# A change to a kernel

A Trainium2 kernel in raw Bass. Each change is traced through the code before it is run; then its result is given, and at the end why.

## The inputs

From the reference program:

~~~python
kernel_name = 'mk_decoder_postln_d4_seqx_r8_3918d8'
~~~

The reference program's inputs, by name, type and shape:

~~~text
x: float32 [8, 128, 256]
ctx_2048: float32 [8, 128, 256]
mask_BxS2_bk0: bool [8, 128]
L0_attn_w_qkv: float32 [3072, 256]
L0_attn_w_proj: float32 [256, 2048]
L0_xattn_Wq: float32 [512, 256]
L0_xattn_Wk: float32 [256, 64]
L0_xattn_Wv: float32 [256, 64]
L0_xattn_Wsk: float32 [256, 64]
L0_xattn_Wsv: float32 [256, 64]
L0_xattn_Wo: float32 [256, 256]
L0_ffn_weight: float32 [256, 256]
L0_ffn_lora_A: float32 [8, 16, 256]
L0_ffn_lora_B: float32 [8, 256, 16]
L0_ffn_router_w: float32 [8, 256]
L1_attn_Wq: float32 [256, 2048]
L1_attn_Wk: float32 [256, 2048]
L1_attn_Wv: float32 [256, 2048]
L1_attn_Wo: float32 [2048, 256]
L1_attn_lambda_init: float32 [16]
L1_xattn_gamma: float32 []
L1_ffn_gate_w: float32 [32, 256]
L1_ffn_Wg: float32 [32, 256, 96]
L1_ffn_Wu: float32 [32, 256, 96]
L1_ffn_Wd: float32 [32, 96, 256]
L1_ffn_cWg: float32 [16, 256, 128]
L1_ffn_cWu: float32 [16, 256, 128]
L1_ffn_cWd: float32 [16, 128, 256]
L2_attn_Wq: float32 [256, 256]
L2_attn_bq: float32 [256]
L2_attn_Wk: float32 [256, 256]
L2_attn_bk: float32 [256]
L2_attn_Wv: float32 [256, 256]
L2_attn_bv: float32 [256]
L2_attn_Wo: float32 [256, 256]
L2_attn_bo: float32 [256]
L2_xattn_w: float32 [256]
L2_xattn_u: float32 [256]
L2_ffn_Wg: float32 [16, 256]
L2_ffn_W1: float32 [16, 176, 256]
L2_ffn_W2: float32 [16, 256, 176]
L2_ffn_W3: float32 [16, 176, 256]
L2_ffn_W1s: float32 [352, 256]
L2_ffn_W2s: float32 [256, 352]
L2_ffn_W3s: float32 [352, 256]
L3_attn_in_proj_w: float32 [256, 1024]
L3_attn_conv_w: float32 [512, 1, 4]
L3_attn_conv_b: float32 [512]
L3_attn_x_proj_w: float32 [512, 160]
L3_attn_dt_proj_w: float32 [128, 512]
L3_attn_dt_proj_b: float32 [512]
L3_attn_out_proj_w: float32 [512, 256]
L3_attn_A_log: float32 [512, 16]
L3_attn_D_param: float32 [512]
L3_ffn_gate_w: float32 [8, 256]
L3_ffn_w1: float32 [8, 128, 256]
L3_ffn_w2: float32 [8, 256, 128]
L3_ffn_w3: float32 [8, 128, 256]
L3_ffn_sw1: float32 [128, 256]
L3_ffn_sw2: float32 [256, 128]
L3_ffn_sw3: float32 [128, 256]
~~~

## The kernel

This version passes the check below. Parts that the changes do not touch are left out, as marked.

~~~python
from collections import namedtuple
from contextlib import ExitStack
import numpy as np
import concourse.bass as bass
from concourse import mybir
F32 = mybir.dt.float32
F32R = mybir.dt.float32r
BF16 = mybir.dt.bfloat16
U16 = mybir.dt.uint16
U8 = mybir.dt.uint8
ALU = mybir.AluOpType
ACT = mybir.ActivationFunctionType
# ... lines 13 to 25 left out
CF = {}
CFN = 0
for _n, _w in (("id", 128), ("bm16", 8), ("cos", 128), ("sin", 128), ("lowq", 1), ("lowk", 1)):
    CF[_n] = (CFN, CFN + _w)
# ... lines 30 to 38 left out
def constants():
    p = np.arange(128)
    cf = np.zeros((128, CFN), np.float32)
    cf[:, CF["id"][0]:CF["id"][1]] = np.eye(128)
    cf[:, CF["bm16"][0]:CF["bm16"][1]] = 0.25 * (p[:, None] // 16 == np.arange(8)[None, :])
    d = p % 16
    j = (d % 8).astype(np.float32)
    theta = np.float32(10000.0) ** (np.float32(-2.0) * j / np.float32(16))
# ... lines 47 to 54 stand in the diff
    cb[:, CB["m0"][0]:CB["m0"][1]] = np.tile(m0, (1, 4))
    mc = np.where(p[:, None] >= p[None, :], 0.0, NEG)
    cb[:, CB["mc"][0]:CB["mc"][1]] = np.tile(mc, (1, 4))
# ... lines 58 to 61 left out
    for jb, segs in enumerate(WIN):
        for src, k0, n, col in segs:
            rel = (k0 + np.arange(n))[None, :] - (32 * jb + q)[:, None]
            ok = (rel <= 0) & (-rel < (64 if src else 32))
# ... lines 66 to 93 left out
        self.sem, self.base = sem, base
    def at(self, n):
        return self.sem, (self.base + n if n > 0 else 0)
class Engine:
    def __init__(self, e, sem):
        self.e, self.sem, self.n, self.seen = e, sem, 0, {}
    def wait_ge(self, sem, value):
        if value > self.seen.get(sem, 0):
            self.seen[sem] = value
            self.e.wait_ge(sem, value)
# ... lines 104 to 108 left out
    def mm(self, o, l, r, start, stop):
        return self.e.matmul(o, l, r, start=start, stop=stop, skip_group_check=True)
# ... lines 111 to 118 left out
    def st3(self, o, a, s, b, op0, op1):
        return self.e.scalar_tensor_tensor(out=o, in0=a, scalar=s, in1=b, op0=op0, op1=op1)
# ... lines 121 to 124 left out
def build(nc, A, out):
    with ExitStack() as ctx:
        def sb(name, shape, dt=F32):
            return ctx.enter_context(nc.sbuf_tensor(name, shape, dt))
        def sem(name):
            return ctx.enter_context(nc.semaphore(name))
        X = sb("X", [128, 8, 256])
        Y = sb("Y", [128, 8, 256])
        XT = sb("XT", [128, 2, 1024])
        CX = sb("CX", [128, 8, 256])
        CT = sb("CT", [128, 2, 1024])
        sm = sb("sm", [128, SMN])
        cf = sb("cf", [128, CFN])
# ... lines 138 to 152 left out
        banks = [ctx.enter_context(nc.psum_tensor(f"ps{i}", [128, 512], F32))[:, :] for i in range(8)]
# ... lines 154 to 170 left out
        def stage(**counts):
            made = {}
            for name, n in counts.items():
                if name not in sems:
                    sems[name], sent[name] = sem("s_" + name), 0
                made[name] = Signal(sems[name], sent[name])
                sent[name] += n
            return namedtuple("Stage", made)(**made)
# ... lines 179 to 191 stand in the diff
            return cf[:, CF[n][0]:CF[n][1]]
        def cbc(n):
            return cb[:, CB[n][0]:CB[n][1]]
        ident = cfc("id")
# ... lines 196 to 205 left out
        def four(i):
            return slice(512 * i, 512 * (i + 1))
        def tok(b):
            return slice(128 * b, 128 * (b + 1))
# ... lines 210 to 217 left out
        def loaded(k):
            return s_w[k % 3], 16 * (k // 3 + 1)
        Ends = namedtuple("Ends", "added aggr rstd normed xturned xt")
        N = {}
# ... lines 222 to 226 left out
        def need_xt(e, l, b):
            if l == 0:
                e.wait_ge(s_x, 16)
            else:
                e.wait_ge(*N[l - 1].xt.at(b + 1))
        def need_x(e, l, b):
            if l == 0:
                e.wait_ge(s_n, 16)
            else:
                e.wait_ge(*N[l - 1].normed.at(b + 1))
        def need_room(e, l):
            if l > 0:
                e.wait_ge(*N[l - 1].added.at(8))
        def dve_add(e, l, b, src, base=None, scalar=None):
            y = Y[:, b, :]
            need_x(e, l, b)
            if scalar is None:
                e.tt(y, src, X[:, b, :] if base is None else base, ALU.add).then_inc(N[l].added.sem, 1)
            else:
                e.st3(y, src, scalar, X[:, b, :], ALU.mult, ALU.add).then_inc(N[l].added.sem, 1)
            e.wait_ge(*N[l].added.at(b + 1))
            e.e.bn_stats(stt[:, b, :], y).then_inc(e.sem, e.up())
            e.settle()
            e.e.bn_aggr(mv[:, b, :], stt[:, b, :]).then_inc(N[l].aggr.sem, 1)
        def pool_rstd(e, l, b):
            e.wait_ge(*N[l].aggr.at(b + 1))
            e.ts(rs[:, b:b + 1], mv[:, b, 1:2], 1e-5, ALU.add).then_inc(e.sem, e.up())
            e.settle()
            e.tt(rs[:, b:b + 1], rs[:, b:b + 1], half[:, b:b + 1], ALU.pow).then_inc(N[l].rstd.sem, 1)
        def dve_norm(e, l, b):
            e.wait_ge(*N[l].rstd.at(b + 1))
            e.ts(X[:, b, :], Y[:, b, :], mv[:, b, 0:1], ALU.subtract, rs[:, b:b + 1], ALU.mult).then_inc(N[l].normed.sem, 1)
        def state_bank(l):
            return banks[7][:, 0:256]
        def need_state_bank(e, l, b):
            if b:
                e.wait_ge(*N[l].xt.at(b))
            elif l > 0 and l != 7:
                e.wait_ge(*N[l - 1].xt.at(8))
        def pe_turn_state(e, l, b):
            e.wait_ge(*N[l].normed.at(b + 1))
            need_state_bank(e, l, b)
            tp(e, state_bank(l)[:, 0:128], X[:, b, 0:128])
            tp(e, state_bank(l)[:, 128:256], X[:, b, 128:256]).then_inc(N[l].xturned.sem, 1)
        def act_copy_state(e, l, b):
            e.wait_ge(*N[l].xturned.at(b + 1))
            e.e.copy(XT[:, :, tok(b)], state_bank(l).rearrange("p (c n) -> p c n", c=2)).then_inc(N[l].xt.sem, 1)
        class Halves:
# ... lines 275 to 278 left out
            def act(self, e):
                need_room(e, self.l)
                for b in range(8):
                    need_xt(e, self.l, b)
                    e.e.copy(self.hi[:, :, tok(b)], XT[:, :, tok(b)]).then_inc(self.T.xh.sem, 1)
# ... lines 284 to 289 left out
        def dve_soft(e, bank, E, m, n, w, done):
            s3 = bank[:, 0:n * w].rearrange("p (n w) -> p n w", n=n)
            e3 = E[:, 0:n * w].rearrange("p (n w) -> p n w", n=n)
            e.red(m[:, 0:n], s3, ALU.max).then_inc(e.sem, e.up())
            e.settle()
            e.tt(e3, s3, m[:, 0:n].unsqueeze(2).broadcast_to([128, n, w]), ALU.subtract).then_inc(done.sem, 1)
        def pe_turn(e, E, T, n=4):
# ... lines 297 to 299 left out
        class GroupedAttention:
# ... lines 301 to 370 left out
            def pe_job(self, e, job):
# ... lines 372 to 380 left out
                elif job[0] == "v":
                    _, g, t0 = job
                    e.wait_ge(*loaded(first_chunk[self.l] + g // 2))
# ... lines 384 to 418 left out
            def pe(self, e):
# ... lines 420 to 422 left out
                for i in range(36):
                    if 0 <= i - 4:
                        j = i - 4
                        g, b = divmod(j, 4)
                        if b == 0 and g % 2 == 0:
                            for t0 in (0, 4):
                                e.wait_ge(*self.emptied["v", g, t0])
# ... lines 430 to 449 left out
            def dve_job(self, e, job):
                T, k = self.T, self.bank(job)
                if job[0] == "o":
# ... lines 453 to 460 left out
                    e.tt(Y[:, b, :], k[:, 0:256], X[:, b, :] if g == 0 else Y[:, b, :],
                         ALU.add).then_inc(T.taken_d.sem, 1)
                elif not self.by_act(job):
                    x, g, h, n = job
                    e.wait_ge(*T.worked.at(self.place[job] + 1))
                    to = self.q[g % 2][:, 1024 * h:1024 * (h + 1)] if x == "q" else self.k[g // 2 % 2]
                    e.e.tensor_copy(to[:, four(n)], k).then_inc(T.taken_d.sem, 1)
            def dve(self, e):
# ... lines 469 to 472 left out
                for i in range(36):
                    if 0 <= i - 2 < 32:
# ... lines 475 to 478 left out
                        e.red(r, self.E[j % 4].rearrange("p (h w) -> p h w", h=4), ALU.add).then_inc(e.sem, e.up())
# ... lines 480 to 492 left out
            def act_split(self, e, g):
                T = self.T
                for src, o, part in self.parts(g):
                    e.wait_ge(*loaded(first_chunk[self.l] + g // 2))
                    if g:
                        e.wait_ge(*T.worked.at(self.place[self.products(g - 1)[-1]] + 1))
                    e.e.copy(self.half(self.WH, o, 2 * src.shape[2]), src).then_inc(T.wh.sem, 1)
            def act_job(self, e, job):
# ... lines 501 to 504 left out
                if job[0] == "v":
                    _, g, t0 = job
                    e.e.copy(self.v[g // 2 % 2][:, 128 * t0:128 * (t0 + 4)], k).then_inc(T.taken_a.sem, 1)
                else:
                    x, g, h, n = job
                    to = self.q[g % 2][:, 1024 * h:1024 * (h + 1)]
                    e.e.copy(to[:, four(n)], k).then_inc(T.taken_a.sem, 1)
            def act(self, e):
# ... lines 513 to 517 left out
                for i in range(36):
                    if 0 <= i - 4:
# ... lines 520 to 524 left out
                        src = banks[4 + (2 * j + 1) % 3].rearrange("p (x h s c) -> p x h s c", x=2, h=2, s=8)
                        o3 = self.o[g % 2].rearrange("p (h n) -> p h n", h=2)
                        for h in range(2):
                            to = o3[:, h, :].rearrange("p (s m x c) -> p m x s c", s=8, m=4, x=2)[:, b]
# ... lines 529 to 531 left out
                    if 0 <= i - 3 < 32:
# ... lines 533 to 535 left out
                        e.e.copy(self.P[j % 2], banks[4 + 2 * j % 3]).then_inc(T.copied.sem, 1)
# ... lines 537 to 546 left out
            def pool(self, e):
                T = self.T
                def split(g):
                    for src, o, part in self.parts(g):
                        n = 2 * src.shape[2]
# ... lines 552 to 554 left out
                        e.tt(self.half(self.WL, o, n), src, self.half(self.WH, o, n), ALU.subtract).then_inc(T.wl.sem, 1)
                split(0)
                for i in range(34):
                    if 0 <= i - 2:
# ... lines 559 to 561 left out
                        e.tt(e3, e3, self.r[j % 3].unsqueeze(2).broadcast_to([128, 4, 128]),
                             ALU.mult).then_inc(T.scaled.sem, 1)
                    if i % 4 == 0 and i < 28:
                        split(i // 4 + 1)
# ... lines 566 to 571 stand in the diff
                room = Room((AR0, 11312))
                rounded = Room((R1, 12288))
                self.qt = room.ring(2, 1024)
                self.kt = room.ring(2, 1024)
                self.A, self.B = room.take(2048), room.take(2048)
                self.Y = Y[:, :, :].rearrange("p b n -> p (b n)")
                Qg, Kg = rounded.take(8 * 1024), rounded.take(4 * 1024)
                self.VP = room.ring(2, 8 * 4 * 36)
# ... lines 580 to 582 left out
                self.qt3 = [b.rearrange("p (c n) -> p c n", c=2) for b in self.qt]
                self.kt3 = [b.rearrange("p (c n) -> p c n", c=2) for b in self.kt]
                self.Q4 = Qg.rearrange("p (s k n) -> p s k n", s=2, n=128)
                self.K4 = Kg.rearrange("p (i s n) -> p i s n", i=2, s=2)
                W0 = W[:, self.k0 % 3, :]
                self.E = [W0[:, 2560 + 512 * i:3072 + 512 * i] for i in range(3)]
                self.P = [self.kt[0][:, four(i)] for i in range(2)]
                self.VT = [self.qt[0][:, 128 * i:128 * (i + 1)] for i in range(2)]
                self.OB = [self.qt[0][:, 256 * i:256 * (i + 1)] for i in (1, 2)]
                self.OU = [self.kt[1][:, four(i)] for i in range(2)]
# ... lines 593 to 599 stand in the diff
            def vp(self, b):
                return self.VP[b % 2].rearrange("p (g c j e) -> p g c j e", g=8, c=4, j=4)
            def pe(self, e):
# ... lines 603 to 630 stand in the diff
                        for c in range(2):
# ... lines 632 to 637 stand in the diff
                        j = i - 5
                        b, g = divmod(j, 8)
                        O = banks[(5, 1)[j // 4 % 2]]
# ... lines 641 to 644 left out
                        v4 = self.VP[b % 2].rearrange("p (g c e) -> p g c e", g=8, c=4)
# ... lines 646 to 648 left out
                    if 0 <= i - 3 < 64:
                        j = i - 3
                        e.wait_ge(*T.exped.at(j + 1))
# ... lines 652 to 669 stand in the diff
                            e.wait_ge(*N[l].added.at(b))
                        elif hf == 0:
                            e.wait_ge(*T.vcopied.at(2))
                        elif b < 6:
                            e.wait_ge(*T.vcopied.at(b + 3 if b + 3 <= 8 else 8))
                        e.wait_ge(*T.divided.at(2 * b + hf if hf else 0))
                        e.wait_ge(*T.lifted.at(2 * b + hf + 1))
                        for x in range(4):
                            t = tp(e, work[:, 36 * x:36 * (x + 1)], self.OU[hf][0:36, tok(x)])
                        t.then_inc(T.upright.sem, 1)
                    if t8 == 6 and 1 <= B <= 8:
                        b = B - 1
                        e.wait_ge(*T.divided.at(2 * b + 2))
                        for j in range(4):
                            t = tp(e, work[0:64, tok(j)], self.OB[b % 2][:, 64 * j:64 * (j + 1)])
                        t.then_inc(T.oturned.sem, 1)
                    if t8 == 0 and 2 <= B <= 9:
                        b = B - 2
                        e.wait_ge(*T.ocopied.at(b + 1))
                        for h in range(4):
                            t = e.mm(work[:, 0:256], self.AO[0:64, tok(h)], self.wo[0:64, h, :], h == 0, h == 3)
# ... lines 691 to 693 left out
            def dve(self, e):
                T, l = self.T, self.l
                for x in range(2):
# ... lines 697 to 718 stand in the diff
                    e.wait_ge(*T.valued.at(8 * (b - 1)))
                    for src, r0, n, c, p0, j in VPIECES:
                        t = e.e.tensor_copy(self.vp(b)[p0:p0 + n, :, c, j, 0:8],
                                            self.VT[b % 2][r0:r0 + n, 64 * src:64 * src + 64].rearrange("p (g d) -> p g d", g=8))
                    t.then_inc(T.vplaced.sem, 1)
                parts_k(0)
                parts_q(0, 0, self.B)
                parts_q(0, 1, self.Y)
                for i in range(77):
                    B, t8 = divmod(i, 8)
                    if (t8 == 3 or t8 == 6) and 1 <= B <= 8:
# ... lines 730 to 738 left out
                        for j in range(4):
                            t = e.tt(ob4[:, j], o4[:, :, j, 0:8], rc3[:, :, j].unsqueeze(2).broadcast_to([128, 4, 8]),
# ... lines 741 to 746 left out
                        dve_norm(e, l, B - 2)
                    if i >= 64:
# ... lines 749 to 760 stand in the diff
                    e.wait_ge(*T.scored.at(i + 1))
                    e.wait_ge(*T.turned.at(i - 2))
                    e.wait_ge(s_al, 16)
                    e.st3(E, banks[2 + i % 2], float(1.0 / np.sqrt(np.float32(8))), alibi[:, t8, :], ALU.mult,
                          ALU.add).then_inc(T.biased.sem, 1)
                    e.wait_ge(*T.biased.at(i + 1))
                    e.wait_ge(*T.exped.at(i - 2))
                    e.red(m[:, 0:1], E[:, 0:64], ALU.max, negate=True)
# ... lines 769 to 805 stand in the diff
                        e.wait_ge(*T.oturned.at(b + 1))
                        e.wait_ge(*T.wout.at(b))
                        a4 = self.AO.rearrange("p (h j q) -> p h j q", h=4, j=4)
                        k4 = banks[0][0:64, :].rearrange("p (j h q) -> p j h q", j=4, h=4)
                        for h in range(4):
                            t = e.e.copy(a4[0:64, h], k4[:, :, h, :])
                        t.then_inc(T.ocopied.sem, 1)
                    if 0 <= i - 3 < 64:
# ... lines 814 to 816 left out
                        e.e.copy(self.P[j % 2], banks[(4, 6)[j % 2]]).then_inc(T.copied.sem, 1)
                    if i < 64:
                        if i == 0 or (t8 == 5 and B < 7):
                            b = 0 if i == 0 else B + 1
# ... lines 821 to 832 stand in the diff
                            t = e.act(E[:, c0:c0 + n], E[:, c0:c0 + n], ACT.Exp, bias=m[:, j:j + 1])
                        t.then_inc(T.exped.sem, 1)
                    if t8 == 4 and 2 <= B <= 9:
                        act_copy_state(e, l, B - 2)
# ... lines 837 to 884 stand in the diff
                room = Room((AR0, 11312), (AR2, 5120))
                rounded = Room((R2, 7168))
# ... lines 887 to 895 left out
                self.T = T = stage(xh=8, xs=8, wh=24, wl=24, worked=160, taken_a=64, taken_d=88, scored=64, softed=64,
# ... lines 897 to 942 left out
            def pe_job(self, e, job):
# ... lines 944 to 952 left out
                elif job[0] == "v":
                    _, g, t0 = job
                    e.wait_ge(*T.wl.at(3 * g + 3))
                    e.wait_ge(*T.xs.at(t0 + 2))
# ... lines 957 to 1021 left out
            def dve_job(self, e, job):
                T, k = self.T, self.bank(job)
                if job[0] == "o":
# ... lines 1025 to 1032 left out
                    e.tt(Y[:, b, :], k[:, 0:256], X[:, b, :] if g == 0 else Y[:, b, :],
                         ALU.add).then_inc(T.taken_d.sem, 1)
                elif not self.by_act(job):
                    x, g, h, n = job
                    e.wait_ge(*T.worked.at(self.place[job] + 1))
                    to = (self.q if x == "q" else self.k)[g % 2][:, 1024 * h:1024 * (h + 1)]
                    e.e.tensor_copy(to[:, four(n)], k).then_inc(T.taken_d.sem, 1)
            def dve(self, e):
# ... lines 1041 to 1043 left out
                e.ts(self.lam, self.lam, 1.0, ALU.add).then_inc(e.sem, e.up())
# ... lines 1045 to 1051 left out
                for i in range(70):
# ... lines 1053 to 1056 left out
                    if 0 <= i - 3 < 64:
# ... lines 1058 to 1060 left out
                        e.tt(E[:, 0:256], E[:, 0:256], E[:, 256:512], ALU.add).then_inc(T.joined.sem, 1)
                    if 0 <= i - 2 < 64:
# ... lines 1063 to 1067 left out
                        e.red(r, self.E[j % 5].rearrange("p (h w) -> p h w", h=4), ALU.add).then_inc(e.sem, e.up())
# ... lines 1069 to 1081 left out
            def act_split(self, e, g):
                T = self.T
                for i, src in enumerate(self.parts(g)):
                    e.wait_ge(*loaded(first_chunk[self.l] + g // 2))
                    if g:
                        e.wait_ge(*T.worked.at(self.place[self.products(g - 1)[-1]] + 1))
                    e.e.copy(self.part(self.WH, i), src).then_inc(T.wh.sem, 1)
            def act_job(self, e, job):
# ... lines 1090 to 1093 left out
                if job[0] == "v":
                    _, g, t0 = job
                    e.e.copy(self.v[g % 2][:, 256 * t0:256 * (t0 + 2)], k).then_inc(T.taken_a.sem, 1)
                else:
                    x, g, h, n = job
                    to = (self.q if x == "q" else self.k)[g % 2][:, 1024 * h:1024 * (h + 1)]
                    e.e.copy(to[:, four(n)], k).then_inc(T.taken_a.sem, 1)
            def act(self, e):
# ... lines 1102 to 1108 left out
                for i in range(70):
                    if 0 <= i - 5 < 64:
# ... lines 1111 to 1113 left out
                        e.e.copy(self.o[j % 2], banks[4 + (2 * j + 1) % 3][:, 0:256]).then_inc(T.gathered.sem, 1)
                    if 0 <= i - 4 < 64:
# ... lines 1116 to 1118 left out
                        e.e.copy(self.P[j % 2], banks[4 + 2 * j % 3][:, 0:256]).then_inc(T.copied.sem, 1)
# ... lines 1120 to 1130 left out
            def pool(self, e):
                T = self.T
                def split(g):
                    for i, src in enumerate(self.parts(g)):
# ... lines 1135 to 1137 left out
                        e.tt(self.part(self.WL, i), src, self.part(self.WH, i), ALU.subtract).then_inc(T.wl.sem, 1)
# ... lines 1139 to 1150 left out
        class Routing:
# ... lines 1152 to 1174 left out
            def dve_top(self, e, src):
                E, k = self.E, self.k
                e.e.tensor_copy(self.pad[:, :, 0:E], src).then_inc(e.sem, e.up())
# ... lines 1178 to 1189 left out
            def dve_less_max(self, e, done):
                e.red(self.m, self.lg, ALU.max).then_inc(e.sem, e.up())
                e.settle()
                e.tt(self.ex, self.lg, self.m.unsqueeze(2).broadcast_to([128, 8, self.E]), ALU.subtract).then_inc(done.sem, 1)
# ... lines 1194 to 1196 left out
            def dve_share(self, e, s):
                e.red(s, self.ex, ALU.add).then_inc(e.sem, e.up())
# ... lines 1199 to 1201 left out
                e.tt(self.ex, self.ex, s.unsqueeze(2).broadcast_to([128, 8, self.E]), ALU.mult).then_inc(e.sem, e.up())
# ... lines 1203 to 1206 left out
        class Lora:
# ... lines 1208 to 1218 left out
            def pe(self, e):
                T, l = self.T, self.l
                e.wait_ge(*loaded(first_chunk[l]))
                self.R.pe(e, self.wr, T.logits)
                for i in range(11):
                    b = i - 2
                    if 0 <= b < 8:
# ... lines 1226 to 1229 left out
                        if b >= 2:
                            e.wait_ge(*N[l].added.at(b - 1))
# ... lines 1232 to 1235 left out
                    if i < 8:
# ... lines 1237 to 1239 left out
                        e.mm(k, XT[:, 1, tok(i)], self.wa[:, 1, :], False, True).then_inc(T.ranked.sem, 1)
# ... lines 1241 to 1265 left out
            def act(self, e):
                T, l = self.T, self.l
                self.R.act_exp(e, T.lessmax, T.lexped)
                for i in range(11):
                    if 0 <= i - 2 < 8:
# ... lines 1271 to 1273 left out
                        e.e.copy(self.at[b % 2], banks[3][:, 0:128]).then_inc(T.copied.sem, 1)
# ... lines 1275 to 1279 left out
        class ColumnAttention:
# ... lines 1281 to 1290 left out
            def pe(self, e):
                T, l = self.T, self.l
                need_room(e, l)
                for i in range(71):
# ... lines 1295 to 1314 left out
                    if i < 64:
# ... lines 1316 to 1320 left out
                        e.mm(banks[i % 3], X[:, b, tok(qc)], self.KB[b % 2][:, four(hp)], True, True).then_inc(T.scored.sem, 1)
# ... lines 1322 to 1329 left out
            def dve(self, e):
                T, l = self.T, self.l
                need_room(e, l)
                for i in range(71):
                    b = i // 8 - 1
                    if i % 8 == 4 and i >= 12:
# ... lines 1336 to 1343 left out
                        e.tt(ox.rearrange("p (n d) -> p n d", n=16), o3[:, :, 0:16],
                             rc.unsqueeze(2).broadcast_to([128, 16, 16]), ALU.mult).then_inc(T.divided.sem, 1)
# ... lines 1346 to 1354 left out
            def act(self, e):
                T, l = self.T, self.l
                e.wait_ge(*T.ones.at(1))
                for c in range(2):
                    e.e.copy(self.v4[:, c, :, 0:16], CT[:, c, :].rearrange("p (b d) -> p b d", d=16)).then_inc(T.vplaced.sem, 1)
                for i in range(71):
                    if 0 <= i - 2 < 64:
# ... lines 1362 to 1364 left out
                        e.e.copy(self.P[j % 3], banks[3 + j % 2]).then_inc(T.copied.sem, 1)
# ... lines 1366 to 1370 left out
            def pool(self, e):
# ... lines 1372 to 1374 left out
                for b in range(8):
                    e.wait_ge(s_y, 32)
                    e.wait_ge(*T.scored.at(8 * (b - 1)))
                    e.tt(self.KB[b % 2].rearrange("p (h n) -> p h n", h=8), CX[:, b, :].unsqueeze(1).broadcast_to([128, 8, 256]),
                         cfc("bm16").unsqueeze(2).broadcast_to([128, 8, 256]), ALU.mult).then_inc(T.keyed.sem, 1)
# ... lines 1380 to 1392 left out
        class Experts:
            LAG = 2
            def __init__(self, l, units, free, turn, entries, scaled_in):
# ... lines 1396 to 1403 left out
                c2 = 2 * count
# ... lines 1405 to 1485 left out
            def pe(self, e):
                T, c2 = self.T, 2 * self.count
# ... lines 1488 to 1547 left out
            def dve_run(self, e):
                T, c2 = self.T, 2 * self.count
# ... lines 1550 to 1591 left out
            def act_run(self, e):
                T, c2 = self.T, 2 * self.count
# ... lines 1594 to 1703 left out
        class RotaryAttention:
# ... lines 1705 to 1884 left out
            def pool(self, e):
# ... lines 1886 to 1894 left out
                def keys(m):
                    b, c = divmod(m, 2)
                    e.wait_ge(*T.roped.at(4 * (b // 4) + 4))
                    e.wait_ge(*T.scored.at(2 * m - 6))
                    e.tt(self.KB[m % 4].rearrange("p (h n) -> p h n", h=8),
                         self.k3[:, c, tok(b)].unsqueeze(1).broadcast_to([128, 8, 128]),
                         cfc("bm16").unsqueeze(2).broadcast_to([128, 8, 128]), ALU.mult).then_inc(T.keyed.sem, 1)
# ... lines 1902 to 2032 left out
        class Mamba:
# ... lines 2034 to 2218 left out
            def dve_squares(self, e, b):
                T, rm, sq = self.T, self.rm[b], self.sq[b]
# ... lines 2221 to 2593 left out
        wkv = WeightedKeyValues(7)
# ... lines 2595 to 2597 left out
        at, place = 0, {}
# ... lines 2599 to 2670 left out
def pack(inputs):
    I = {k: np.asarray(v) for k, v in inputs.items()}
# ... lines 2673 to 2677 left out
    if 0 in LAYERS:
        wq, wp = I["L0_attn_w_qkv"], I["L0_attn_w_proj"]
# ... lines 2680 to 2747 left out
    cf, cb, al, sel = constants()
# ... lines 2749 to 2759 left out
def kernel(**inputs):
# ... lines 2761 to 2763 left out
    arrays, A = {}, {}
    for name, a in pack(inputs).items():
        arrays[f"in_{name}"] = a
        A[name] = nc.dram_tensor(f"in_{name}", a.shape, mybir.dt.from_np(a.dtype), kind="ExternalInput").ap()
# ... lines 2768 to 2771 left out
~~~

## The check

Each version is built for the chip and then run in the instruction-level simulator with its race detector on. The run must end, and the outputs must be finite and agree with the reference within bounds. A version can fail by a data race, a semaphore race, a deadlock, NaN or inf, wrong values, a read of memory that it has not written, or a refusal by the build. The simulator fills memory that was never written with NaN and refuses most reads of bytes that still belong to an earlier tile. The race detector takes semaphore waits and drains, with what follows from them, as order. Queue order serves between TensorE's matmuls and transposes, except in the row-tile case below; on another engine it does not order a compute instruction's write after an earlier compute instruction's read, whatever the distance. It also counts as data races, when nothing orders them, two engines on one PSUM bank and 32-partition quadrant, reads included; two matmuls from different row tiles of one tiling mode into one bank and quadrant; and two Pool instructions in which different Q7 cores both read or both write the same 16 partitions, the cores being counted from each operand's start partition. A wait on an engine's compute instruction covers its earlier compute instructions. Most reads of SBUF or PSUM bytes last written under another tensor's name are refused, padding included.

## Change 1, to the kernel above

~~~diff
--- before.py
+++ after.py
@@ -47,8 +47,8 @@
     ang = (np.arange(1, 129, dtype=np.float32)[None, :] * theta[:, None].astype(np.float32)).astype(np.float32)
     cf[:, CF["cos"][0]:CF["cos"][1]] = np.cos(ang)
     cf[:, CF["sin"][0]:CF["sin"][1]] = np.sin(ang) * np.where(d < 8, -1.0, 1.0)[:, None]
-    cf[:, CF["lowq"][0]] = -1.0 * (p % 32 // 8 == 2)
-    cf[:, CF["lowk"][0]] = -1.0 * (p % 32 // 8 == 1)
+    cf[:, CF["lowq"][0]] = -1.0 * (p % 32 % 3 == 2)
+    cf[:, CF["lowk"][0]] = -1.0 * (p % 32 % 3 == 1)
     cb = np.zeros((128, CBN), np.float32)
     cb[:, CB["idb"][0]:CB["idb"][1]] = np.eye(128)
     m0 = np.where(p[:, None] % 16 == p[None, :] % 16, 0.0, NEG)
@@ -179,13 +179,13 @@
         s_own = {n: sem("s_own_" + n) for n in ("pe", "dve", "act", "pool", "sp")}
         s_x, s_c, s_n, s_y, s_al, s_sel, s_m, s_out = (sem("s_" + n) for n in ("x", "c", "n", "y", "al", "sel", "m", "out"))
         s_w = [sem(f"s_w{i}") for i in range(3)]
-        s_q = [sem(f"s_q{i}") for i in range(2)]
-        s_k = [sem(f"s_k{i}") for i in range(2)]
-        s_b = [sem(f"s_b{i}") for i in range(2)]
+        s_q = [sem(f"s_q{i}") for i in range(6)]
+        s_k = [sem(f"s_k{i}") for i in range(3)]
+        s_b = [sem(f"s_b{i}") for i in range(3)]
         s_sh, s_table = [sem(f"s_sh{i}") for i in range(3)], sem("s_table")
-        sq = nc.dram_tensor("sq", (2, 2, 16, 3, 8, 512), F32).ap()
+        sq = nc.dram_tensor("sq", (2, 2, 16, 8, 3, 512), F32).ap()
         shd = nc.dram_tensor("shd", (48, 1024), F32).ap()
-        sk = nc.dram_tensor("sk", (2, 2, 8, 3, 8, 512), F32).ap()
+        sk = nc.dram_tensor("sk", (2, 2, 8, 8, 3, 512), F32).ap()
         def smc(n):
             return sm[:, SM[n][0]:SM[n][1]]
         def cfc(n):
@@ -566,6 +566,7 @@
                 for b in range(8):
                     pool_rstd(e, self.l, b)
         class WindowAttention:
+            PARTS = ((0, 0, 128), (0, 128, 512), (1, 0, 512))
             def __init__(self, l):
                 self.l = l
                 self.k0 = first_chunk[l]
@@ -593,7 +594,7 @@
                 self.wq = W0[:, 0:1024].rearrange("p (c n) -> p c n", c=4)
                 self.wkv = W0[:, 1024:1536].rearrange("p (i c n) -> p i c n", i=4, c=2)
                 self.wo = W0[:, 1536:2560].rearrange("p (h n) -> p h n", h=4)
-                self.T = stage(zeroed=5, padded=2, wproj=8, qcopied=4, kcopied=4, phi=6, plo=6, vproj=8, vcopied=8,
+                self.T = stage(zeroed=2, wproj=12, qcopied=6, kcopied=6, phi=9, plo=9, vproj=8, vcopied=8,
                                vplaced=8, scored=64, biased=64, maxed=64, exped=64, turned=64, copied=64, valued=64,
                                lifted=16, upright=16, divided=16, oturned=8, ocopied=8, wout=8)
                 released[self.k0] = self.T.wout.at(8)
@@ -603,28 +604,47 @@
                 T, l = self.T, self.l
                 work = banks[0]
                 need_room(e, l)
-                for n in range(2):
-                    e.wait_ge(*loaded(self.k0))
-                    e.wait_ge(s_y, 32)
-                    for b in range(4 * n, 4 * n + 4):
+                e.wait_ge(*loaded(self.k0))
+                e.wait_ge(s_y, 32)
+                def queries(p, s, k):
+                    n, t0, t1 = self.PARTS[p]
+                    for c in range(4):
+                        t = e.mm(k[:, 0:t1 - t0], self.wq[:, c, tok(s)],
+                                 (CT if c < 2 else XT)[:, c % 2, 512 * n + t0:512 * n + t1], c == 0, c == 3)
+                    t.then_inc(T.wproj.sem, 1)
+                def keys(p, i, k):
+                    n, t0, t1 = self.PARTS[p]
+                    src = XT if i == 0 else CT
+                    for c in range(2):
+                        t = e.mm(k[0:64, 0:t1 - t0], self.wkv[:, 2 * i, c, :], src[:, c, 512 * n + t0:512 * n + t1], c == 0,
+                                 c == 1)
+                    t.then_inc(T.wproj.sem, 1)
+                for p in range(2):
+                    for b in range(1) if p == 0 else range(1, 4):
                         need_xt(e, l, b)
-                    for c2 in range(2):
-                        e.wait_ge(*T.kcopied.at(2 * n))
-                        e.wait_ge(*T.qcopied.at(2 * n + c2))
-                        for c in range(4):
-                            t = e.mm(work, self.wq[:, c, tok(c2)], (CT if c < 2 else XT)[:, c % 2, four(n)], c == 0, c == 3)
-                        t.then_inc(T.wproj.sem, 1)
+                    for s in range(2):
+                        queries(p, s, banks[4 * p + s])
                     for i in range(2):
-                        e.wait_ge(*T.qcopied.at(2 * n + 2))
-                        e.wait_ge(*T.kcopied.at(2 * n + i))
-                        src = XT if i == 0 else CT
-                        e.mm(work[0:64, :], self.wkv[:, 2 * i, 0, :], src[:, 0, four(n)], True, False)
-                        e.mm(work[0:64, :], self.wkv[:, 2 * i, 1, :], src[:, 1, four(n)], False,
-                             True).then_inc(T.wproj.sem, 1)
+                        if p == i == 1:
+                            need_xt(e, l, 7)
+                        keys(p, i, banks[4 * p + 2 + i])
+                def last_part(x):
+                    if x == 0:
+                        e.wait_ge(*T.vcopied.at(1))
+                        for b in range(4, 8):
+                            need_xt(e, l, b)
+                    e.wait_ge(*T.qcopied.at(4 + min(x, 2)))
+                    e.wait_ge(*T.kcopied.at(4 + max(x - 2, 0)))
+                    if x < 2:
+                        queries(2, x, work)
+                    else:
+                        keys(2, x - 2, work)
                 def vals(b):
-                    if b < 2:
-                        e.wait_ge(*T.kcopied.at(4))
-                        e.wait_ge(*T.vcopied.at(b))
+                    if b == 0:
+                        e.wait_ge(*T.qcopied.at(1))
+                    elif b == 1:
+                        e.wait_ge(*T.kcopied.at(6))
+                        e.wait_ge(*T.vcopied.at(1))
                     else:
                         e.wait_ge(*T.divided.at(2 * (b - 2) + 1))
                     for i, src in ((0, XT), (1, CT)):
@@ -632,6 +652,7 @@
                             t = e.mm(work[:, 64 * i:64 * (i + 1)], src[:, c, tok(b)], self.wkv[:, 2 * i + 1, c, :], c == 0,
                                      c == 1)
                     t.then_inc(T.vproj.sem, 1)
+                vals(0)
                 for i in range(77):
                     B, t8 = divmod(i, 8)
                     if 0 <= i - 5 < 64:
@@ -652,18 +673,20 @@
                         e.wait_ge(*T.copied.at(j - 1))
                         pe_turn(e, self.E[j % 3], banks[(4, 6)[j % 2]]).then_inc(T.turned.sem, 1)
                     if i < 64:
-                        if i == 0:
-                            vals(0)
                         if t8 == 5 and B < 7:
                             vals(B + 1)
                         r, s = 32 * (t8 % 4), t8 // 4
                         k = banks[2 + i % 2]
                         e.wait_ge(*T.biased.at(i - 1))
-                        e.wait_ge(*T.plo.at(3 if B < 4 else 6))
+                        e.wait_ge(*T.kcopied.at(4))
+                        e.wait_ge(*T.qcopied.at(4))
+                        e.wait_ge(*T.plo.at(3 if B == 0 else 6 if B < 4 else 9))
                         for j, mems, k0, n, col in SCORES:
                             t = e.mm(k[:, col:col + mems * n], self.Q4[r:r + 24, s, 4 * B + j, :],
                                      self.K4[r:r + 24, 0:mems, s, 128 * B + k0:128 * B + k0 + n], True, True)
                         t.then_inc(T.scored.sem, 1)
+                        if i < 4:
+                            last_part(i)
                     if (t8 == 2 or t8 == 5) and 1 <= B <= 8:
                         b, hf = B - 1, int(t8 == 5)
                         if hf == 0 and b:
@@ -697,22 +720,30 @@
                     e.wait_ge(*T.zeroed.at(x + 1))
                     for _, _, n, c, p0, j in VPIECES:
                         e.e.memset(self.vp(x)[p0:p0 + n, :, c, j, 8:9], 1.0).then_inc(e.sem, e.up())
-                for n in range(2):
+                def copy_keys(p, i):
+                    n, t0, t1 = self.PARTS[p]
+                    k = banks[4 * p + 2 + i] if p < 2 else banks[0]
+                    e.wait_ge(*T.wproj.at(4 * p + 3 + i))
+                    e.e.tensor_copy(self.kt3[n][0:64, 1 - i, t0:t1], k[0:64, 0:t1 - t0]).then_inc(T.kcopied.sem, 1)
+                def parts_k(p):
+                    n, t0, t1 = self.PARTS[p]
+                    s4 = self.A.rearrange("p (i s n) -> p i s n", i=2, s=2)[:, :, :, t0:t1]
+                    to = self.K4[:, :, :, 512 * n + t0:512 * n + t1]
+                    e.wait_ge(*T.phi.at(3 * p + 1))
                     for i in range(2):
-                        e.wait_ge(*T.wproj.at(4 * n + 3 + i))
-                        e.e.tensor_copy(self.kt3[n][0:64, 1 - i, :], banks[0][0:64, :]).then_inc(T.kcopied.sem, 1)
-                def parts_k(n):
-                    s4 = self.A.rearrange("p (i s n) -> p i s n", i=2, s=2)
-                    to = self.K4[:, :, :, four(n)]
-                    e.wait_ge(*T.phi.at(3 * n + 1))
-                    e.st3(to, to, cfc("lowk"), s4, ALU.mult, ALU.add).then_inc(T.plo.sem, 1)
-                def parts_q(n, s, sg):
-                    src = sg.rearrange("p (h k q) -> p h k q", h=4, q=32)
-                    to = self.Q4[:, s, 16 * n:16 * n + 16, :].rearrange("p k (h q) -> p h k q", h=4)
-                    e.wait_ge(*T.phi.at(3 * n + s + 2))
+                        t = e.st3(to[:, i], to[:, i], cfc("lowk"), s4[:, i], ALU.mult, ALU.add)
+                    t.then_inc(T.plo.sem, 1)
+                def parts_q(p, s, sg):
+                    n, t0, t1 = self.PARTS[p]
+                    src = sg.rearrange("p (h k q) -> p h k q", h=4, q=32)[:, :, t0 // 32:t1 // 32]
+                    to = self.Q4[:, s, 16 * n + t0 // 32:16 * n + t1 // 32, :].rearrange("p k (h q) -> p h k q", h=4)
+                    e.wait_ge(*T.phi.at(3 * p + s + 2))
                     for h in range(4):
                         t = e.st3(to[:, h], to[:, h], cfc("lowq"), src[:, h], ALU.mult, ALU.add)
                     t.then_inc(T.plo.sem, 1)
+                for p in range(2):
+                    for i in range(2):
+                        copy_keys(p, i)
                 def place_values(b):
                     e.settle()
                     e.wait_ge(*T.vcopied.at(b + 1))
@@ -749,12 +780,20 @@
                         continue
                     if i == 0:
                         place_values(0)
-                    if i == 8:
+                    if i == 2:
+                        copy_keys(2, 0)
                         parts_k(1)
-                    if i == 10:
+                    if i == 3:
+                        copy_keys(2, 1)
                         parts_q(1, 0, self.B)
+                    if i == 4:
+                        parts_q(1, 1, self.Y)
+                    if i == 12:
+                        parts_k(2)
+                    if i == 14:
+                        parts_q(2, 0, self.B)
                     if i == 22:
-                        parts_q(1, 1, self.A)
+                        parts_q(2, 1, self.A)
                     if t8 == 5 and B < 7:
                         place_values(B + 1)
                     E, m = self.E[i % 3], self.m[i % 3]
@@ -769,37 +808,84 @@
                     e.red(m[:, 1:2], E[:, 64:192], ALU.max, negate=True)
                     e.red(m[:, 2:4], E[:, 192:512].rearrange("p (j w) -> p j w", j=2), ALU.max,
                           negate=True).then_inc(T.maxed.sem, 1)
+            def act_queries(self, e, p, s):
+                T = self.T
+                n, t0, t1 = self.PARTS[p]
+                e.wait_ge(*T.wproj.at(4 * p + s + 1))
+                k = banks[4 * p + s] if p < 2 else banks[0]
+                e.e.copy(self.qt3[n][:, s, t0:t1], k[:, 0:t1 - t0]).then_inc(T.qcopied.sem, 1)
+            def act_parts_k(self, e, p):
+                n, t0, t1 = self.PARTS[p]
+                e.wait_ge(s_k[p], 128)
+                for i in range(2):
+                    t = e.e.copy(self.K4[:, i, :, 512 * n + t0:512 * n + t1],
+                                 self.A.rearrange("p (i s n) -> p i s n", i=2, s=2)[:, i, :, t0:t1])
+                t.then_inc(self.T.phi.sem, 1)
+            def act_parts_q(self, e, p, s, sg):
+                n, t0, t1 = self.PARTS[p]
+                e.wait_ge(s_q[2 * p + s], 64)
+                e.e.copy(self.Q4[:, s, 16 * n + t0 // 32:16 * n + t1 // 32, :].rearrange("p k (h q) -> p h k q", h=4),
+                         sg.rearrange("p (h k q) -> p h k q", h=4, q=32)[:, :, t0 // 32:t1 // 32]).then_inc(self.T.phi.sem, 1)
+            def send_q(self, e, p, s):
+                n, t0, t1 = self.PARTS[p]
+                e.wait_ge(*self.T.qcopied.at(2 * p + s + 1))
+                e.e.dma_start(sq[n, s].rearrange("g d v n -> (g d) v n")[:, :, t0:t1],
+                              self.qt3[n][:, s, t0:t1].unsqueeze(1).broadcast_to([128, 3, t1 - t0])).then_inc(s_b[p], 16)
+            def send_k(self, e, p, i):
+                n, t0, t1 = self.PARTS[p]
+                e.wait_ge(*self.T.kcopied.at(2 * p + 2))
+                e.e.dma_start(sk[n, i].rearrange("g d v n -> (g d) v n")[:, :, t0:t1],
+                              self.kt3[n][0:64, i, t0:t1].unsqueeze(1).broadcast_to([64, 3, t1 - t0])).then_inc(s_b[p], 16)
+            def bring_q(self, e, p, s, sg):
+                n, t0, t1 = self.PARTS[p]
+                s3 = sg.rearrange("p (h n) -> p h n", h=4)[:, :, t0:t1]
+                for r in range(4):
+                    src = sq[n, s].rearrange("(r h) d v n -> r (d v) h n", r=4)[r][:, :, t0:t1]
+                    e.e.dma_start(s3[32 * r:32 * r + 24], src).then_inc(s_q[2 * p + s], 16)
+            def bring_k(self, e, p):
+                n, t0, t1 = self.PARTS[p]
+                s4 = self.A.rearrange("p (i s n) -> p i s n", i=2, s=2)[:, :, :, t0:t1]
+                for r in range(4):
+                    for i in range(2):
+                        src = sk[n, i].rearrange("(s r) d v n -> r (d v) s n", s=2)[r][:, :, t0:t1]
+                        e.e.dma_start(s4[32 * r:32 * r + 24, i], src).then_inc(s_k[p], 16)
+            def act_late(self, e, i):
+                if i < 2:
+                    self.act_queries(e, 2, i)
+                if i == 2:
+                    self.act_parts_k(e, 1)
+                if i == 3:
+                    self.act_parts_q(e, 1, 0, self.B)
+                if i == 4:
+                    self.act_parts_q(e, 1, 1, self.Y)
+                if i == 12:
+                    self.act_parts_k(e, 2)
+                if i == 14:
+                    self.act_parts_q(e, 2, 0, self.B)
+                if i == 22:
+                    self.act_parts_q(e, 2, 1, self.A)
             def act(self, e):
                 T, l = self.T, self.l
                 need_room(e, l)
-                for n in range(2):
-                    for c2 in range(2):
-                        e.wait_ge(*T.wproj.at(4 * n + c2 + 1))
-                        e.e.copy(self.qt3[n][:, c2, :], banks[0]).then_inc(T.qcopied.sem, 1)
-                def parts_k(n):
-                    e.wait_ge(s_k[n], 128)
-                    e.e.copy(self.K4[:, :, :, four(n)],
-                             self.A.rearrange("p (i s n) -> p i s n", i=2, s=2)).then_inc(T.phi.sem, 1)
-                def parts_q(n, s, sg):
-                    e.wait_ge(s_q[s], 64 * (n + 1))
-                    e.e.copy(self.Q4[:, s, 16 * n:16 * n + 16, :].rearrange("p k (h q) -> p h k q", h=4),
-                             sg.rearrange("p (h k q) -> p h k q", h=4, q=32)).then_inc(T.phi.sem, 1)
-                e.wait_ge(s_b[0], 192)
-                e.wait_ge(*T.zeroed.at(5))
-                s3 = self.Y.rearrange("p (h n) -> p h n", h=4)
-                for r in range(4):
-                    e.e.dma_start(s3[32 * r:32 * r + 24],
-                                  sq[0, 1].rearrange("(r h) v d n -> r (v d) h n", r=4)[r]).then_inc(s_q[1], 16)
-                parts_k(0)
-                parts_q(0, 0, self.B)
-                parts_q(0, 1, self.Y)
+                self.act_queries(e, 0, 0)
+                self.act_queries(e, 0, 1)
+                self.send_q(e, 0, 1)
+                e.wait_ge(s_b[0], 64)
+                e.wait_ge(*N[l - 1].normed.at(8))
+                self.bring_q(e, 0, 1, self.Y)
+                self.act_queries(e, 1, 0)
+                self.act_queries(e, 1, 1)
+                self.act_parts_k(e, 0)
+                self.act_parts_q(e, 0, 0, self.B)
+                self.act_parts_q(e, 0, 1, self.Y)
+                e.wait_ge(s_b[1], 64)
                 for i in range(77):
                     B, t8 = divmod(i, 8)
                     if (t8 == 2 or t8 == 5) and 1 <= B <= 8:
                         b, hf = B - 1, int(t8 == 5)
                         e.wait_ge(*T.valued.at(8 * b + 4 * hf + 4))
                         e.wait_ge(*T.upright.at(2 * b + hf - 1))
-                        e.wait_ge(s_b[1], 192)
+                        e.wait_ge(s_b[2], 64)
                         e.e.copy(self.OU[hf][0:36, :], banks[(5, 1)[hf]][0:36, :]).then_inc(T.lifted.sem, 1)
                     if t8 == 7 and 1 <= B <= 8:
                         b = B - 1
@@ -821,12 +907,7 @@
                             e.wait_ge(*T.vproj.at(b + 1))
                             e.wait_ge(*T.vplaced.at(b - 1))
                             e.e.copy(self.VT[b % 2], banks[0][:, 0:128]).then_inc(T.vcopied.sem, 1)
-                        if i == 8:
-                            parts_k(1)
-                        if i == 10:
-                            parts_q(1, 0, self.B)
-                        if i == 22:
-                            parts_q(1, 1, self.A)
+                        self.act_late(e, i)
                         E, m = self.E[i % 3], self.m[i % 3]
                         e.wait_ge(*T.maxed.at(i + 1))
                         for j, (c0, n) in enumerate(SEG):
@@ -837,48 +918,38 @@
             def pool(self, e):
                 T = self.T
                 need_room(e, self.l)
-                for x in self.VP + [self.A, self.B, self.Y]:
-                    if x is self.Y:
-                        e.wait_ge(*N[self.l - 1].normed.at(8))
+                for x in self.VP:
                     e.e.memset(x, 0.0).then_inc(T.zeroed.sem, 1)
                 for b in range(8):
                     pool_rstd(e, self.l, b)
             def sp(self, e):
                 T = self.T
-                def bring_k(n):
-                    e.wait_ge(*T.kcopied.at(2 * n + 2))
-                    for i in range(2):
-                        for v in range(3):
-                            e.e.dma_start(sk[n, i, :, v], self.kt3[n][0:64, i, :]).then_inc(s_b[n], 16)
-                    e.wait_ge(s_b[n], 96)
-                    e.wait_ge(*T.zeroed.at(5))
-                    e.wait_ge(*T.plo.at(n))
-                    s4 = self.A.rearrange("p (i s n) -> p i s n", i=2, s=2)
-                    for r in range(4):
-                        for i in range(2):
-                            e.e.dma_start(s4[32 * r:32 * r + 24, i],
-                                          sk[n, i].rearrange("(s r) v d n -> r (v d) s n", s=2)[r]).then_inc(s_k[n], 16)
-                def send_q(n):
-                    e.wait_ge(*T.qcopied.at(2 * n + 2))
-                    for s in range(2):
-                        for v in range(3):
-                            e.e.dma_start(sq[n, s, :, v], self.qt3[n][:, s, :]).then_inc(s_b[n], 16)
-                    e.wait_ge(s_b[n], 192)
-                def bring_q(n, s, sg):
-                    s3 = sg.rearrange("p (h n) -> p h n", h=4)
-                    for r in range(4):
-                        e.e.dma_start(s3[32 * r:32 * r + 24],
-                                      sq[n, s].rearrange("(r h) v d n -> r (v d) h n", r=4)[r]).then_inc(s_q[s], 16)
-                bring_k(0)
-                send_q(0)
-                bring_q(0, 0, self.B)
-                bring_k(1)
-                send_q(1)
-                e.wait_ge(*T.plo.at(2))
-                bring_q(1, 0, self.B)
-                e.wait_ge(*T.plo.at(4))
-                e.wait_ge(s_q[1], 64)
-                bring_q(1, 1, self.A)
+                need_room(e, self.l)
+                self.send_q(e, 0, 0)
+                self.send_k(e, 0, 0)
+                self.send_k(e, 0, 1)
+                e.wait_ge(s_b[0], 64)
+                self.bring_k(e, 0)
+                self.bring_q(e, 0, 0, self.B)
+                for s in range(2):
+                    self.send_q(e, 1, s)
+                for i in range(2):
+                    self.send_k(e, 1, i)
+                e.wait_ge(s_b[1], 64)
+                e.wait_ge(*N[self.l - 1].normed.at(8))
+                self.bring_k(e, 1)
+                self.bring_q(e, 1, 0, self.B)
+                self.bring_q(e, 1, 1, self.Y)
+                for s in range(2):
+                    self.send_q(e, 2, s)
+                for i in range(2):
+                    self.send_k(e, 2, i)
+                e.wait_ge(s_b[2], 64)
+                e.wait_ge(*T.plo.at(5))
+                self.bring_k(e, 2)
+                self.bring_q(e, 2, 0, self.B)
+                e.wait_ge(*T.plo.at(7))
+                self.bring_q(e, 2, 1, self.A)
         class DifferenceAttention:
             def __init__(self, l):
                 self.l = l
~~~

### Trace

1. The diff, hunk by hunk:
 - `lowq`/`lowk`: the row test goes from `p % 32 // 8` to `p % 32 % 3`.
 - Semaphores: `s_q` 2 to 6, `s_k` and `s_b` 2 to 3. DRAM `sq`, `sk` swap their 3 and 8 axes.
 - `PARTS`: (n, t0, t1) = (0,0,128), (0,128,512), (1,0,512).
 - `stage`: zeroed 2, wproj 12, qcopied/kcopied 6, phi/plo 9; `padded` goes.
 - PE: parts 0 and 1 projected into banks 0-3 and 4-7, part 2 through bank 0 at i = 0..3; `vals(0)` moves before the loop; new waits before scores.
 - DVE: `copy_keys`, `parts_k`, `parts_q` per part, at i = 2, 3, 4, 12, 14, 22.
 - ACT: copies per part, DMAs for q(0,1), `act_late`.
 - Pool: no memset of `A`, `B`, `Y`.
 - SP: send and bring per part; broadcast sources.

2. Do masks and layout agree? `sq[n, s]` is now (g, d, v, n). The send views it as `(g d) v n`, [128, 3, t1-t0], matching the source broadcast over 3. The bring takes `r (d v) h n`: 24 rows of stride 512, row = 3d + v, so v = row % 3. The old row was 8v + d, v = row // 8. `p % 32 % 3 == 2` still selects v = 2 for q and v = 1 for k. Q and K use the same row order, so the 24-row contraction pairs the same terms. Only destination elements may not repeat; the Trainium skill allows a DMA source to repeat. Legal and consistent.

3. Counts. PE wproj: part 0 gives 1-4, part 1 gives 5-8, `last_part(0..3)` gives 9-12. ACT waits `4 * p + s + 1`: 1, 2, 5, 6, 9, 10. DVE waits `4 * p + 3 + i`: 3, 4, 7, 8, 11, 12. `s_b[p]` gets two q sends and two k sends, 4 x 16 = 64. `s_k[p]` gets 8 x 16 = 128, `s_q[2p+s]` gets 64. Every wait asks for a full total, so increments of several DMAs or of two queues cannot meet it early. phi and plo run k0, q00, q01, k1, q10, q11, k2, q20, q21 = 1..9 on both engines, matching `3 * p + 1` and `3 * p + s + 2`.

4. PSUM at the start. Could the previous layer still hold a bank? `need_room` waits its eight adds. Bank 7 is the state bank, read by ACT after the adds; `keys(1, 1)` writes it and `if p == i == 1: need_xt(e, l, 7)` waits xt.at(8). The previous layer's last uses of banks 1-6 lie in omitted lines; their output adds are what is waited for. XT is read for part 0 after b = 0, for part 1 after b = 1..3, for part 2 after b = 4..7.

5. Bank 0 onwards. `vals(0)` waits qcopied.at(1), the ACT read of q(0,0). `last_part(0)` waits vcopied.at(1); x = 1 waits qcopied 5; x = 2 qcopied 6; x = 3 kcopied 5; `vals(1)` at i = 5 waits kcopied 6. Banks 2 and 3 are scored after kcopied 4, banks 4, 6, 5, 1 are used by PE after that same qcopied 4/kcopied 4 wait. No open pair there.

6. Is there a cycle? ACT before the loop waits s_b[0], s_k[0], s_q[0], s_q[1], s_b[1]. These need SP, the first eight projections and the DVE copies, which precede DVE's `parts_k(0)`. PE's eight projections wait on no copy of this layer. At i = 0 PE scores after plo 3, then waits vcopied 1, which ACT gives from the already issued `vals(0)`. ACT i = 0 takes wproj 9. PE i = 2 needs biased 1 and qcopied 6 (ACT i = 1, needing maxed 1 before it and wproj 10). DVE i = 2 takes wproj 11, then waits phi 4, which ACT gives at i = 2 before its maxed wait. DVE i = 3 takes wproj 12, which PE issues after kcopied 5 from DVE i = 2; PE's turn at i = 3 needs exped 1 only. SP waits plo 5 (DVE i = 3) and plo 7 (DVE i = 12); ACT i = 22 waits s_q[5], sent after plo 7. PE i = 32 waits plo 9, DVE i = 22. It runs through.

7. Staging reuse. `bring_k(1)` writes A columns 128:512 of each 512 block while ACT and DVE may read 0:128: disjoint bytes; B alike. `bring_k(2)` overwrites all after plo 5, covering k1 and q10 (each plo follows its phi, so ACT's reads too). `bring_q(2, 1, self.A)` follows plo 7. Y: q01 uses columns 0:128, q11 128:512, both brought after `normed.at(8)`. The first `dve_add` writes Y near i = 16, behind wout, and PE at i = 8 waits plo 6, so the Y reads are ordered.

8. DMA sources overwritten. `VT` and `OB` lie in qt[0], `P` in kt[0]; ACT waits s_b[1] = 64 before the loop, and s_b[0] = 64 earlier. DVE writes OB much later, behind ACT's work. `OU` lies in kt[1]; ACT waits s_b[2] = 64 before writing it.

9. Score readiness. B = 0 reads Q4 slots 0..3 and K4 tokens 0:128, written by part 0: plo 3. B = 1..3 use slots 4..15, plo 6. B = 4..7 plo 9. Slots `16 * n + t0 // 32` give 0..3, 4..15, 16..31. Correct.

10. The removed memsets. Brings write rows 32r..32r+23; ACT and DVE still process all 128 partitions, so rows 24-31 of A, B and Y are read unfilled. For Y the previous layer wrote all rows and normed is waited. A is AR0 columns 4096:6144 and B 6144:8192 of the shared arena; whether earlier layers wrote those rows stands in omitted lines. The layer is not the first (`N[l - 1]`). Results land in rows 24-31 of Q4 and K4, which matmuls skip (`r:r + 24`), so stale finite values do no harm. If never written, this read would be refused. The ordering of such old writes rests on `need_room`.

11. Operand legality: ACT and DVE read PSUM, none of it goes to Pool; each output is at most 512 fp32 wide, one bank. The `to[:, i]` split keeps [128, 2, n] on all tensor operands. VP is still cleared, and DVE waits zeroed x + 1 with two increments.

12. Weighing: no race, cycle or count error is found. The riskiest new access is the read of rows 24-31 of A and B without a memset; the printed lines close its effect on values through `r:r + 24`, and its initialisation depends on earlier use of AR0. The forecast is a pass with that reserve.

Verdict before the run: it passes the check (chance of passing: 75 in 100).

### Result

The version passed the check. It also gave the right result on a Trainium2 chip.

## Why change 1 passed

A near version failed with a data race:

~~~text
PsumBankConflict: PSUM bank conflict (core 0): PE WRITE(ps7) and the earlier Activation READ(ps7) both use PSUM bank 7, partitions 0-31, and nothing orders them: the earlier instruction is Activation instruction #244 and engine PE is only synchronized with Activation instructions through #243.
Prior Instruction I-18824 : ACT TensorCopy wait:S[s_xturned]>=8 out=[dt.float32@XT_set+896:[[2048, 128], [1024, 2], [1, 128]]] in=[dt.float32@ps7_set:[[512, 128], [1, 256]]]  update:S[s_xt]++1
[cut]
~~~

From that version to this one:

~~~diff
--- before.py
+++ after.py
@@ -626,4 +626,6 @@
                         queries(p, s, banks[4 * p + s])
                     for i in range(2):
+                        if p == i == 1:
+                            need_xt(e, l, 7)
                         keys(p, i, banks[4 * p + 2 + i])
                 def last_part(x):
~~~

The place where the near version broke is bank 7. PE used to project only into `work = banks[0]`. Now `keys(p, i, banks[4 * p + 2 + i])` with p = i = 1 writes bank 4 + 2 + 1 = 7, which is also `state_bank`. There ACT's `act_copy_state` of the previous layer still reads the eighth transposed state.

`need_room` waits only for that layer's adds, which come before the norm, the transpose and this copy. Part 1 waits `need_xt` for b = 1 to 3, at most xt 4. PE's own last transpose waited `N[l].xt.at(b)` with b = 7, so PE knew of seven copies. `need_xt(e, l, 7)` raises this to `xt.at(8)`, the increment on the eighth copy itself.

The near version lacks exactly this wait and its `if p == i == 1:`. Its message names a PE write and an Activation read of ps7. The read waits `s_xturned>=8`, writes XT at +896 = 7 × 128 and increments `s_xt`: the eighth copy. PE was synchronized only through the ACT instruction before it.

The deciding rule is in the stated check and the message: two engines on one bank and quadrant need an order. The Trainium skill's PSUM page calls such an overlap a hardware error on the chip.

The trace in hindsight. The forecast was right. Step 4 decided it: it found `keys(1, 1)` on bank 7 and closed it with `need_xt(e, l, 7)`, xt 8.

Step 11 is false as worded: "each output is at most 512 fp32 wide". That holds for the matmul outputs; `act_parts_q` writes 12 × 128 = 1536 elements per partition for part 1 and 16 × 128 = 2048 for part 2, into SBUF.

Step 12 ranked rows 24-31 of A and B as the riskiest access, while the near version broke at bank 7. Steps 4 and 10 rested on left-out lines for the earlier use of banks 1-6 and of AR0. The pass settles both for the checker: no conflict on those banks and no refused read of unwritten bytes.

To carry over. When projections are spread over more PSUM banks, check for each newly used bank which engine last read it in the previous layer, and whether a wait covers that very read; a wait for that layer's adds does not cover a transpose copy that follows them.
